# A change to a kernel

A Trainium2 kernel in Tile. Each change is traced through the code before it is run; then its result is given, and at the end why.

## The inputs

From the reference program:

~~~python
kernel_name = 'mk_adj_ffn_d2_adj_256_383f1e'
~~~

The reference program's inputs, by name, type and shape:

~~~text
x: float32 [3327, 256]
adj: int32 [3327, 3327]
L0_gnn_W: float32 [256, 256]
L0_gnn_b: float32 [256]
L0_ffn_gate_w: float32 [256, 16]
L0_ffn_gate_b: float32 [16]
L0_ffn_w1: float32 [16, 256, 512]
L0_ffn_w2: float32 [16, 256, 512]
L0_ffn_w3: float32 [16, 512, 256]
L1_gnn_W: float32 [256, 256]
L1_gnn_a: float32 [512]
L1_ffn_router_w1: float32 [256, 128]
L1_ffn_router_b1: float32 [128]
L1_ffn_router_w2: float32 [128, 6]
L1_ffn_router_b2: float32 [6]
L1_ffn_expert_w1: float32 [6, 256, 256]
L1_ffn_expert_b1: float32 [6, 256]
L1_ffn_expert_w2: float32 [6, 256, 256]
L1_ffn_expert_b2: float32 [6, 256]
L1_ffn_expert_w3: float32 [6, 256, 256]
L1_ffn_expert_b3: float32 [6, 256]
~~~

## The kernel

This version passes the check below. Parts that the changes do not touch are left out, as marked.

~~~python
from contextlib import ExitStack, contextmanager, nullcontext
import concourse.bass as bass
import concourse.tile as tile
from concourse import mybir
from concourse.ap import dram_disjoint_views
from concourse.masks import make_identity, make_upper_triangular
from concourse._compat import with_exitstack
F32 = mybir.dt.float32
I32 = mybir.dt.int32
BF16 = mybir.dt.bfloat16
F32R = mybir.dt.float32r
DRAM = bass.MemoryType.DRAM
AF = mybir.ActivationFunctionType
OP = mybir.AluOpType
AX = mybir.AxisListType
PSUM = bass.MemoryType.PSUM
P = 128
# ... lines 18 to 46 left out
):
    nc = tc.nc
    N, D = x.shape
    E0, _, H0 = ffn0_w1.shape
    E1, _, H1 = ffn1_w1.shape
    RH = router_w1.shape[1]
    KD = D // P
    NT = -(-N // P)
    NP = NT * P
    NF = N // P
    BT = 4
    CHUNKS = [list(range(t, min(t + BT, NT))) for t in range(0, NT, BT)]
    GRAPH = [CHUNKS[:3]]
    while sum(map(len, GRAPH)) < len(CHUNKS):
        c = sum(map(len, GRAPH))
        GRAPH.append(CHUNKS[c : c + (2 if len(CHUNKS) - c > 2 else 1)])
    DL = D - 1
    assert RH == P and D == KD * P
    def rows(t):
        return min(P, N - t * P)
# ... lines 67 to 73 stand in the diff
    MASK = len(GRAPH[0]) * BT * P
    NE = sum(map(len, GRAPH[0]))
# ... lines 76 to 82 stand in the diff
    assert EARLY1 < LATE1 and len(LOW) >= len(GRAPH[0])
    LATE0 = USUAL0 - 8
# ... lines 85 to 90 stand in the diff
    work = ctx.enter_context(tc.tile_pool(name="work", bufs=2))
    ps_mm = ctx.enter_context(tc.tile_pool(name="ps_mm", bufs=2, space=PSUM))
    ps_c = [ctx.enter_context(tc.tile_pool(name=f"ps_{c}", bufs=2, space=PSUM)) for c in range(3)]
    xs = keep.tile([P, NT, D], F32, name="xs")
    hd = dram.tile([NP, D], F32, name="hd")
    lists = [
        dram.tile([E * NP + 2 * P, 3], I32, name=f"list{i}") for i, E in enumerate((E0, E1))
    ]
    views = [dram_disjoint_views(li[:, :], 2 * NT) for li in lists]
    hd_of = dram_disjoint_views(hd[:, :], 2)
    xd = dram.tile([NP + P, D], F32, name="xd")
    xd_of = dram_disjoint_views(xd[:, :], 2)
    xe = dram.tile([NP + P, D], F32, name="xe")
    zd = dram.tile([2 * NP, D], F32, name="zd")
    *zviews, zd_low = dram_disjoint_views(zd[:, :], 2 * SLOTS1 + 1)
    def row_bc(v, name, t=None):
        n = v.shape[0]
        t = const.tile([P, n], F32, name=name) if t is None else t
        nc.scalar.dma_start(t, bass.AP(tensor=v.tensor, offset=v.offset, ap=[[0, P], [1, n]]))
# ... lines 110 to 118 left out
    ones = const.tile([P, P], F32, name="ones")
    nc.vector.memset(ones, 1.0)
    ones_h = const.tile([P, P], BF16, name="ones_h")
# ... lines 122 to 124 left out
    def iota(name, shape, pattern, base, mult, dtype=F32):
# ... lines 126 to 129 left out
    later = []
    rev = iota("rev", [P, BT, E0], [[0, BT], [-1, E0]], E0, 0)
    start_e = iota("start_e", [P, BT, E0], [[0, BT], [NP, E0]], 0, 0)
    def slot_numbers(name, size, back):
        t = const.tile([P, 4], F32, name=name)
        nc.gpsimd.iota(t[:, 0:2], pattern=[[-back, 2]], base=0, channel_multiplier=1, allow_small_or_imprecise_dtypes=True)
        nc.gpsimd.iota(t[:, 2:3], pattern=[[0, 1]], base=0, channel_multiplier=size, allow_small_or_imprecise_dtypes=True)
        later.append(lambda: nc.vector.tensor_scalar(t[:, 3:4], t[:, 0:1], float(back), None, op0=OP.is_lt))
        return t
    slot_p = slot_numbers("slot_p", P, 2)
    slot_p1 = slot_numbers("slot_p1", S1, 3)
    odd = const.tile([P, 1], F32, name="odd")
    nc.gpsimd.iota(odd.bitcast(I32), pattern=[[0, 1]], base=0, channel_multiplier=1)
    halves = const.tile([P, 2], F32, name="halves")
    def halves_later():
        nc.vector.tensor_scalar(odd.bitcast(I32), odd.bitcast(I32), 1, None, op0=OP.bitwise_and)
# ... lines 146 to 151 stand in the diff
        nc.gpsimd.iota(where, pattern=[[P, NT], [0, 2], [0, 3]], base=0, channel_multiplier=1)
        wheres.append(where)
    nc.gpsimd.iota(wheres[1][:, :, :, 0], pattern=[[2 * P, NT], [1, 2]], base=0, channel_multiplier=2)
    none = const.tile([P, 1], F32, name="none")
    some = const.tile([P, 1], F32, name="some")
    def none_later():
        nc.vector.tensor_scalar(none, slot_p[:, 0:1], float(N - NF * P), None, op0=OP.is_ge)
        nc.vector.tensor_scalar(some, none, -1.0, 1.0, op0=OP.mult, op1=OP.add)
        nc.vector.tensor_scalar(none, none, float(FAR), None, op0=OP.mult)
    later.append(none_later)
    small = {}
    def operands():
        for i, w in enumerate((gnn0_wt, gnn1_w)):
            small[f"w{i}"] = (by_chunk(w, f"w{i}t", w0[1][i][:, :, :D]), row_bc(w[DL, :], f"w{i}r", w0[1][i][:, 0, D : 2 * D]))
        small["gw"], small["gb"] = by_chunk(gate_w, "gw"), row_bc(gate_b, "gb")
        small["a"] = row_bc(gnn1_a[D:], "a_bc")
        small["rw1"] = by_chunk(router_w1, "rw1")
        small["rb1"] = const.tile([P, 1], F32, name="rb1")
        nc.scalar.dma_start(small["rb1"], router_b1.rearrange("(p o) -> p o", o=1))
        small["rw2"] = const.tile([P, E1], F32, name="rw2")
# ... lines 172 to 175 left out
    def free_places():
        spare = [w.rearrange("p a b -> p (a b)" if len(w.shape) == 3 else "p a b c -> p (a b c)") for w in w0[0]]
        for i, li in enumerate(lists):
# ... lines 179 to 187 left out
            for t, to, base, step in pieces:
                nc.gpsimd.memset(t, 0)
                at = t[:, :, 0]
# ... lines 191 to 202 left out
    last = {}
    under_way = {"list": [], "slot": []}
    def few_under_way(kind, ins):
        names = under_way[kind]
        if len(names) >= 4:
            tc.add_manual_dep(ins.ins, names[-4], mybir.DependencyInfo(mybir.DependencyClass.Sync, mybir.DependencyReason.DATA))
        names.append(ins.ins.name)
        return ins
    def rsqrt(v, n):
        r = work.tile([P, BT], F32, name="ln_rstd")[:, :n]
        nc.vector.tensor_scalar(r.bitcast(I32), v.bitcast(I32), 1, None, op0=OP.arith_shift_right)
# ... lines 214 to 221 left out
    def norm(ts, gpsimd=False):
        n = len(ts)
        st = work.tile([P, BT, 6], F32, name="ln_st")
# ... lines 225 to 242 left out
    def dispatch(blk, logits, E, rows_of, seen, second_softmax):
        n, t0 = len(blk), blk[0]
        def col(name):
            return work.tile([P, BT], F32, name=name)[:, :n]
        def full(name):
            return work.tile([P, BT, E0], F32, name=name)[:, :n, :E]
# ... lines 249 to 259 left out
        v, hot = [], []
# ... lines 261 to 280 left out
        nc.vector.tensor_tensor(took, hot[0], hot[1], op=OP.add)
# ... lines 282 to 284 left out
        ps = ps_mm.tile([P, 512], F32, name="mm")
# ... lines 286 to 291 left out
        at = full("t_at")
        nc.vector.tensor_tensor(at, pos, start_e[:, :n, :E], op=OP.add)
        sums = work.tile([P, E0], BF16, name="t_sums")[:, :E]
        with nc.allow_low_precision("counts up to the number of tiles"):
            nc.vector.tensor_reduce(sums, took.rearrange("p t e -> p e t"), AX.X, OP.add)
        if not second_softmax and t0 <= HEAD[-1][-1] < t0 + n:
            head = work.tile([P, E0], BF16, name="t_head", bufs=1)
            with nc.allow_low_precision("counts up to the number of tiles"):
                nc.vector.tensor_reduce(head, took[:, : HEAD[-1][-1] + 1 - t0, :].rearrange("p t e -> p e t"), AX.X, OP.add)
            nc.vector.tensor_tensor(seen_head, seen, head, op=OP.add)
        nc.vector.tensor_tensor(seen, seen, sums, op=OP.add)
        if second_softmax and blk is LOW[-1]:
            nc.vector.tensor_copy(seen_low, seen)
        idx = work.tile([P, 2, BT], I32, name="t_idx")
        for i in range(2):
            nc.vector.tensor_tensor(hot[i], hot[i], at, op=OP.mult)
            nc.vector.tensor_reduce(v[i], hot[i], AX.X, OP.add)
            if blk[-1] >= NF:
                nc.vector.tensor_scalar(v[i][:, n - 1 :], v[i][:, n - 1 :], none, None, op0=OP.max)
# ... lines 311 to 322 stand in the diff
        if low is not None:
            nc.tensor.matmul(ps[:, E : 2 * E], ones_h, low, start=True, stop=True)
        def small(name, w=E, dtype=F32):
# ... lines 326 to 332 stand in the diff
        if mixed:
            nc.vector.tensor_copy(d.rearrange(by_turn, h=2), nt.rearrange(by_half, h=2))
        else:
            nc.vector.tensor_copy(d[:, :E], nt)
        if taken is not None:
            nc.vector.tensor_tensor(d[:, :E], d[:, :E], taken, op=OP.subtract)
        if low is not None:
            lim = small("s_lim", G)
            for i in range(G // E):
                nc.vector.tensor_tensor(lim[:, i * E : (i + 1) * E], ps[:, E : 2 * E], start_e[:, 0, :E], op=OP.add)
        if finals:
            at0 = small("s_at0", G)
            nc.vector.scalar_tensor_tensor(at0[:, :E], taken, float(size), start_e[:, 0, :E], op0=OP.mult, op1=OP.add)
            nc.vector.tensor_scalar(d[:, E:], d[:, :E], 1.0, None, op0=OP.min)
            nc.vector.tensor_tensor(d[:, :E], d[:, :E], d[:, E:], op=OP.subtract)
            nc.vector.scalar_tensor_tensor(at0[:, E:], d[:, :E], float(size), at0[:, :E], op0=OP.mult, op1=OP.add)
        nc.vector.tensor_tensor_scan(end, ones[:, :G], d, 0.0, op0=OP.mult, op1=OP.add)
        le, hot, es = small("s_le", G + 1), small("s_hot", G), small("s_es", 2)
        number, place = slot_p[:, 0:2], slot_p[:, 2:3]
# ... lines 352 to 387 left out
        second = small("s_second", 2)
# ... lines 389 to 396 left out
        if first:
            own = small("s_own")
            nc.vector.tensor_copy(own, d)
        nc.vector.tensor_tensor(d, end, d, op=OP.subtract)
        if first:
            had = small("s_had")
            if mixed:
                nc.vector.tensor_scalar(had, end, end[:, E - 1 : E], float(first), op0=OP.subtract, op1=OP.add)
            else:
                nc.vector.tensor_scalar(had, d, -1.0, float(first), op0=OP.mult, op1=OP.add)
            nc.vector.tensor_scalar(had, had, 0.0, None, op0=OP.max)
            nc.vector.tensor_tensor(had, had, own, op=OP.min)
            if mixed:
                nc.vector.tensor_copy(own.rearrange(by_half, h=2), had.rearrange(by_turn, h=2))
                had = own
        if taken is not None and not finals:
            nc.vector.tensor_tensor(d, d, taken, op=OP.subtract)
        if mixed:
            nc.vector.scalar_tensor_tensor(d.rearrange(by_turn, h=2), end.rearrange(by_turn, h=2), float(size),
                                           start_e[:, 0, :E].rearrange(by_half, h=2), op0=OP.mult, op1=OP.add)
        else:
            nc.vector.scalar_tensor_tensor(d, d, -float(size), at0 if finals else start_e[:, 0, :E], op0=OP.mult, op1=OP.add)
        nc.vector.tensor_tensor(hot, hot, d, op=OP.mult)
        at = small("s_at", 1)
        nc.vector.tensor_reduce(at, hot, AX.X, OP.add)
        nc.vector.scalar_tensor_tensor(at, le[:, G:], float(E * NP), at, op0=OP.mult, op1=OP.add)
        out = small("s_out", 5, I32)
        nc.vector.tensor_scalar(out[:, 3:4], le[:, G:], -1.0, 1.0, op0=OP.mult, op1=OP.add)
        nc.vector.tensor_copy(out[:, 0:1], es[:, 0:1])
        nc.vector.tensor_scalar(out[:, 1:2], at, place, float(E * NP), op0=OP.add, op1=OP.min)
        if low is not None:
            bad = work.tile([P, 1], BF16, name="s_bad", bufs=1)
            nc.vector.tensor_scalar(at, at, place, second[:, 0:1], op0=OP.add, op1=OP.is_lt)
            nc.vector.tensor_scalar(bad, slot_p[:, 0:1], float(late), at, op0=OP.is_ge, op1=OP.mult)
            early["bad"] = bad
# ... lines 432 to 437 stand in the diff
        nc.vector.tensor_tensor(table[:, 3:4], table[:, 3:4], ps[:, 0:1], op=OP.add)
        nc.vector.tensor_scalar(table[:, 3:4], table[:, 3:4], 1.0, None, op0=OP.min)
        nc.vector.tensor_scalar(table[:, 4:5], table[:, 3:4], -1.0, 1.0, op0=OP.mult, op1=OP.add)
    def asked(table, s):
        with in_order(), ExitStack() as behind:
            for name in ("slot", "dve", "act", "pool"):
                behind.enter_context(tc.issue_after(last[name].ins))
            _, (is_one,) = nc.values_load_multi_w_load_instructions(table[s : s + 1, 3:4], min_val=0, max_val=1, bass_reorder=False)
            tc.mark_branch_hint_location(f"more{s}", "LikelyTaken", [e.engine for e in (nc.tensor, nc.vector, nc.scalar, nc.gpsimd, nc.sync)])
        return is_one, f"more{s}"
    @contextmanager
    def more(is_one, label):
        last.clear()
        under_way["slot"].clear()
        with tc.If(is_one > 0, label=label, preferred_fallthrough_block=True):
            yield
        last.clear()
        under_way["slot"].clear()
    def in_order():
        return tc.issue_after(last["who"].ins) if "who" in last else nullcontext()
    def expert(table, s, E):
        with in_order():
            return (nc.sync.value_load(table[s : s + 1, 0:1], min_val=0, max_val=E - 1),
                    nc.sync.value_load(table[s : s + 1, 2:3], min_val=0, max_val=1))
    def load(tile_, source, which):
        e, new = which
        last["who"] = nc.sync.dma_start(tile_, source(bass.ds(e, 1)), cond=new, bounds_check="skip_entire_dma")
    def places(table, s, E, rows_of, size):
        who = io.tile([P, size // P, 3], I32, name="who", bufs=16)
        with in_order():
# ... lines 468 to 473 stand in the diff
        for h in range(n):
            last["pool"] = nc.gpsimd.indirect_dma_start(
                out=xg[:, h, :], out_offset=None, in_=of,
                in_offset=bass.IndirectOffsetOnAxis(ap=who[:, h, 1:2], axis=0),
            )
            if n > 1:
                few_under_way("slot", last["pool"])
        return xg
    def bank(c, shape):
        return ps_c[c].tile(shape, F32, name=f"acc{c}") if c >= 0 else ps_mm.tile(shape, F32, name="mm")
    def turned(xg, c):
        n = xg.shape[1]
        ps = bank(c, [P, KD, n * P])
        with tc.issue_after(last["slot"].ins) if "slot" in last else nullcontext():
            for h in range(n):
                for k in range(KD):
                    nc.tensor.transpose(ps[:, k, h * P : (h + 1) * P], xg[:, h, k:D:KD], ident)
# ... lines 491 to 501 stand in the diff
            last["z"] = nc.gpsimd.indirect_dma_start(
                out=zviews[n * s + h], out_offset=bass.IndirectOffsetOnAxis(ap=who[:, h, 0:1], axis=0),
                in_=y[:, h, :], in_offset=None, bounds_check=2 * NP - 1, oob_is_err=False,
            )
            few_under_way("slot", last["z"])
            if s < LATE1:
                z_ready.append(last["z"].ins.name)
    def weight(who, h):
        return who.bitcast(F32)[:, h, 2:3]
    z_ready = []
    def results(blk, zp, low=None, z=None):
        n, t0 = len(blk), blk[0]
        z = zp.tile([P, BT, 2, D], F32, name="z") if z is None else z
        of, case = (zd, {}) if low is None else (zd_low, dict(cond=low, bounds_check="skip_entire_dma"))
        ins = nc.sync.dma_start(z[:, :n], of[2 * t0 * P : 2 * (t0 + n) * P, :].rearrange("(t p k) d -> p t k d", p=P, k=2), **case)
        if low is not None:
            for name in z_ready:
                tc.add_manual_dep(ins.ins, name, mybir.DependencyInfo(mybir.DependencyClass.Sync, mybir.DependencyReason.DATA))
# ... lines 520 to 524 left out
    def stored(engine, blk, z):
        full = [t for t in blk if t < NF]
# ... lines 527 to 529 left out
        for lo, hi in last_rows() if blk[-1] >= NF else ():
# ... lines 531 to 555 left out
        mask = group_tile(big, F32R, "big", g, ce)
# ... lines 557 to 560 left out
    def extended(w, r, name, pool):
        t = pool.tile([P, KD, D + 1], F32, name=name)
        nc.vector.tensor_tensor(t[:, :, :D], w, r[:, None, :].to_broadcast([P, KD, D]), op=OP.subtract)
        nc.vector.memset(t[:, : KD - 1, D:], 0.0)
        nc.vector.tensor_scalar(t[:, KD - 1, D:], slot_p[:, 0:1], float(P - 1), None, op0=OP.is_equal)
        return t
    def store(blk):
        to, x_ = stream([t for t in blk if t < NF], of_chunk(xd_of, blk))
        with tc.issue_after(last["h"].ins):
            nc.scalar.dma_start(to, x_)
            for lo, hi in last_rows() if blk[-1] >= NF else ():
                nc.scalar.dma_start(xd_of[1][NF * P + lo : NF * P + hi, :], xs[lo:hi, NF, :])
    def in_turn(those):
        now, those = those[:2], those[2:]
        while now:
            for i, one in enumerate(list(now)):
                try:
                    next(one)
                    yield
                except StopIteration:
                    now.remove(one)
# ... lines 582 to 591 stand in the diff
        return groups + ([[NF]] if NF < NT else [])
# ... lines 593 to 599 stand in the diff
                    r = rows(t)
                    ps = ps_mm.tile([P, D + 1], F32, name="mm")
                    for k in range(KD):
                        nc.tensor.matmul(ps[:r], aT[:, k, i * P : i * P + r], wx[:, k, :],
                                         start=(k == 0), stop=(k == KD - 1))
                    rden = work.tile([P, 1], F32, name="rden", bufs=4)
                    nc.vector.reciprocal(rden[:r], ps[:r, D:])
                    update(t, r, ps, rden)
                    if i == 1:
                        yield
                yield
                h = norm(blk)
                if name == "0":
                    store(blk)
                nc.scalar.dma_start(of_chunk(hd_of, blk)[t0 * P : (t0 + n) * P, :].rearrange("(t p) d -> p t d", p=P), h[:, :n, :])
                yield
                hT = tmp.tile([P, KD, BT * P], F32, name="aT")
                for k in range(KD):
                    ps = ps_mm.tile([P, BT * P], F32, name="mm")
# ... lines 619 to 623 left out
            post, left = iter(()), 0
            head = ready[0][0] if ready else 0
            ready = ready or [[t] for t in CHUNKS[0][:2]] + [CHUNKS[0][2:]] + CHUNKS[1:]
            for b, block in enumerate(GRAPH):
# ... lines 628 to 668 left out
                for c, blk in enumerate(block):
                    w = min(BT * P, (block[-1][-1] + 1) * P - block[c][0] * P, N - block[c][0] * P)
                    aT = tmp.tile([P, KD, BT * P], F32, name="aT")
# ... lines 672 to 674 left out
                post, left = in_turn([finish(*p) for p in parts]), steps * len(parts)
# ... lines 676 to 678 left out
        ps = ps_mm.tile([P, BT * P], F32, name="mm")
# ... lines 680 to 686 left out
    seen0 = keep.tile([P, E0], BF16, name="seen0")
    nc.vector.memset(seen0, 0.0)
    seen_head = keep.tile([P, E0], BF16, name="seen_head")
# ... lines 690 to 692 left out
    def prepare0(y, g):
        full = [t for t in g if t < NF]
# ... lines 695 to 707 left out
            last["lo"] = nc.vector.tensor_tensor(y[:, t, 1, :DL], h[:, i, :DL], y[:, t, 0, :DL].bitcast(F32),
                                                 op=OP.subtract)
# ... lines 710 to 732 left out
            ps = ps_mm.tile([P, KD, P], F32, name="mm")
# ... lines 734 to 745 left out
    def operands_early():
        with tc.issue_after(last["h"].ins):
            operands()
        with tc.issue_after(last["lo"].ins):
            for do in later:
                do()
    class Later:
        def __init__(self, i):
            self.i = i
        def __getitem__(self, at):
            return wx[self.i][at]
    NC0 = H0 // P
    stage = ctx.enter_context(ExitStack())
    io = stage.enter_context(tc.tile_pool(name="io", bufs=3))
    wts = stage.enter_context(tc.tile_pool(name="wts", bufs=1))
    w0 = [
        (
            wts.tile([P, KD, H0], F32, name=f"w1_{b}"),
            wts.tile([P, KD, H0], F32, name=f"w2_{b}"),
            wts.tile([P, NC0 // 2, 2, D], F32, name=f"w3_{b}"),
        )
# ... lines 767 to 772 stand in the diff
            who[s] = places(early["table"], s, E0, lists[0], P)
    WB, BB = 3 * 2 * H1, 3 * 2 * H1 + D
    w1d = dram.tile([E1, P, BB + 2 * 2], F32, name="w1d")
    packs = []
    for e in range(E1):
        packs += [(w1d[e, :, i * 2 * H1 : (i + 1) * 2 * H1], w[e].rearrange("(p k) h -> p (k h)", k=2))
                  for i, w in enumerate((ffn1_w1, ffn1_w2, ffn1_w3))]
        packs += [(w1d[e, :, WB:BB], bass.AP(tensor=ffn1_b3.tensor, offset=ffn1_b3.offset + e * D, ap=[[0, P], [1, D]]))]
        packs += [(w1d[e, :, BB + 2 * i : BB + 2 * i + 2], b[e].rearrange("(p c) -> p c", c=2))
                  for i, b in enumerate((ffn1_b1, ffn1_b2))]
    assert 4 * 3 >= len(REST)
    for t in range(0, NT + 1, 6):
# ... lines 785 to 804 stand in the diff
        if s >= EARLY0 + 4 and packs:
            with tc.issue_after(silu.ins):
                nc.scalar.dma_start(*packs.pop(0))
        last["silu"], last["hid"] = silu, nc.vector.tensor_mul(hid, hid, ps[1])
# ... lines 809 to 844 stand in the diff
                xT[s + 1] = turned(xg[s + 1], 1 if s + 1 < EARLY0 else -1)
            if first <= s < end:
                hid[s] = hidden0(s, xT.pop(s))
            if not first and s == end - 1:
                spare = const.tile([P, 1], F32, name="spare")
                nc.scalar.activation(spare, half[:, 0:1], AF.Exp, bias=hid[s][:, 0, 0:1], scale=0.0)
            if first <= s - 1:
                out0(s - 1, who[s - 1], hid.pop(s - 1))
            if not first:
# ... lines 854 to 859 stand in the diff
    def loaded1(g):
        of, x_ = stream(g, xd)
        with in_order():
            nc.sync.dma_start(x_, of)
    def added1(g):
        of, x_ = stream(g, xe)
        nc.gpsimd.dma_start(x_, of, accum_op=OP.add)
    def weighted1(y, g, h):
        n = len(g)
        er = work.tile([P, BT], F32, name="er")
        for i in range(n):
            prod = work.tile([P, D], F32, name="upd")
            nc.vector.scalar_tensor_tensor(prod, h[:, i, :], 1.0, wx["a"], op0=OP.mult, op1=OP.mult,
                                           accum_out=er[:, i : i + 1])
        w = work.tile([P, BT], F32, name="w")
# ... lines 875 to 877 left out
        nc.vector.tensor_tensor(cols[:, :, 1, DL], w[:, :n], cols[:, :, 0, DL].bitcast(F32), op=OP.subtract)
# ... lines 879 to 887 left out
    def head1(i):
# ... lines 889 to 894 left out
        if i in (4, 5, 6, 7):
            with tc.issue_after(last["silu"].ins), tc.issue_after(last["hid"].ins):
                if i % 2 == 0:
                    early["h"] = norm(HEAD[i // 2 - 2])
                else:
                    weighted1(pools1[0], HEAD[i // 2 - 2], early["h"])
    def graph1_ahead(i):
        with in_order():
            a = load_adj(pools1[1], GRAPH[0], groups_of(GRAPH[0])[i])
        if i < AHEAD:
            ahead1[1][0, i] = mask_of(a, pools1[2], GRAPH[0], groups_of(GRAPH[0])[i], 0.0, OP.not_equal)
        else:
            ahead1[0][0, i] = a
    slots0(0, USUAL0)
    assert not packs
    with more(*early["more"]):
        slots0(USUAL0, SLOTS0)
        for g in HEAD:
# ... lines 913 to 918 stand in the diff
        nc.vector.tensor_scalar(slope[:r], rden[:r], LEAKY_SLOPE, None, op0=OP.mult)
        nc.scalar.activation(o[:r], ps[:r, :D], AF.Copy, scale=slope[:r])
        nc.vector.scalar_tensor_tensor(o[:r], ps[:r, :D], rden[:r], o[:r], op0=OP.mult, op1=OP.max)
# ... lines 922 to 928 stand in the diff
        nc.scalar.activation(rh[:, : n * P], ps[:, : n * P], AF.Relu, bias=small["rb1"])
        yield
        logits = choose(n, [rh], [small["rw2"]], E1, small["rb2"])
        yield
        yield from dispatch(blk, logits, E1, views[1], seen1, True)
        yield
    stage = ctx.enter_context(ExitStack())
    NC1 = H1 // P
    io = stage.enter_context(tc.tile_pool(name="io1", bufs=2))
    wts = stage.enter_context(tc.tile_pool(name="wts1", bufs=1))
    w1s = [wts.tile([P, BB + 2 * 2], F32, name=f"v_{b}") for b in range(3)]
    def routed1():
        early["table"], early["had"] = slot_table(E1, seen1, S1, slot_p1, first=EARLY1)
        for s in range(EARLY1):
            who[s] = places(early["table"], s, E1, lists[1], S1)
    def weights1(s, i):
        return w1s[s % 3][:, i * 2 * H1 : (i + 1) * 2 * H1].rearrange("p (k h) -> p k h", k=2)
    def layer1(s, i, src):
        ps = bank(2 if s < EARLY1 or i == 0 else 1, [P, NC1, S1])
        dst = io.tile([P, NC1, S1], F32, name=f"h{i}")
        w = weights1(s, i)
        for c in range(NC1):
            for k in range(2):
                ins = nc.tensor.matmul(ps[:, c, :], w[:, k, c : H1 : NC1], src[:, k, :], start=(k == 0), stop=(k == 1))
                if i == 1:
                    last["slot"] = ins
            last["act"] = nc.scalar.activation(dst[:, c, :], ps[:, c, :], AF.Relu,
                                 bias=w1s[s % 3][:, BB + 2 * i + c : BB + 2 * i + c + 1])
        return dst
    def out1(s, who, h2):
        ps = bank(1 if s < EARLY1 else 0, [P, 2, D])
        w = weights1(s, 2)
        for h in range(2):
            for c in range(NC1):
# ... lines 963 to 969 stand in the diff
    who = {}
    graph("1", prepare1, 0.0, OP.not_equal, wx[1], update1, after1, 8, routed1, pools=pools1, ahead=ahead1, ready=list(REST))
    graph1.close()
    table1 = slot_table(E1, seen1, S1, slot_p1, taken=early["had"], low=seen_low, late=LATE1 - EARLY1, finals=True)
    def table1_of(s):
        return (early["table"], s) if s < EARLY1 else (table1, s - EARLY1)
    xg, xT, h1, h2, zs = {}, {}, {}, {}, {}
    def slots1(first, end):
        for s in range(first - 3, end + 1):
            if first <= s - 1 < end:
                out1(s - 1, who[s - 1], h2.pop(s - 1))
            if first <= s + 2 < end:
                load(w1s[(s + 2) % 3], lambda e: w1d[e].rearrange("o p w -> p (o w)"), expert(*table1_of(s + 2), E1))
            known = EARLY1 if s < EARLY1 - 2 else end
            for i in range(max(who, default=-1) + 1, min(s + 5, known)):
                who[i] = places(*table1_of(i), E1, lists[1], S1)
            for i in range(max(xg, default=-1) + 1, min(s + 4, known)):
                xg[i] = rows_in(who[i], hd_of[0][: NE * P, :] if i < EARLY1 else hd[:, :])
            if first <= s < end:
                h2[s] = layer1(s, 1, h1.pop(s))
            if first <= s + 1 < end:
                h1[s + 1] = layer1(s + 1, 0, xT.pop(s + 1))
            if first <= s + 2 < end:
# ... lines 993 to 999 stand in the diff
                with in_order():
                    early["low"] = nc.sync.value_load(table1_of(USUAL1)[0][USUAL1 - EARLY1 : USUAL1 - EARLY1 + 1, 4:5], min_val=0, max_val=1)
            if not first and s == LATE1 + 2:
                early["more"] = asked(*table1_of(USUAL1))
            if not first and 0 <= s - LATE1 < len(LOW):
                results(LOW[s - LATE1], tail, early["low"], zs[s - LATE1])
            if not first and 0 <= s - LATE1 - 2 < len(LOW):
                summed(LOW[s - LATE1 - 2], zs[s - LATE1 - 2])
                stored(nc.sync, LOW[s - LATE1 - 2], zs.pop(s - LATE1 - 2))
    tail = ctx.enter_context(tc.tile_pool(name="tail", bufs=len(CHUNKS)))
    slots1(0, USUAL1)
    with more(*early["more"]):
        slots1(USUAL1, SLOTS1)
# ... lines 1013 to 1032 left out
def kernel(**inputs):
# ... lines 1034 to 1038 left out
    for name, source, transposed in _INS:
# ... lines 1040 to 1042 left out
        args.append(nc.dram_tensor(f"in_{name}", a.shape, mybir.dt.from_np(a.dtype), kind="ExternalInput").ap())
    shape = np.asarray(inputs["x"]).shape
    args.append(nc.dram_tensor("out_x", shape, F32, kind="ExternalOutput").ap())
# ... lines 1046 to 1049 left out
~~~

## The check

Each version is built for the chip and then run in the instruction-level simulator with its race detector on. The run must end, and the outputs must be finite and agree with the reference within bounds. A version can fail by a data race, a semaphore race, a deadlock, NaN or inf, wrong values, a read of memory that it has not written, or a refusal by the build. The simulator fills memory that was never written with NaN and refuses most reads of bytes that still belong to an earlier tile. Tile gives a tile its slot at its first write; tiles of one tag take their slots in the order in which the code first writes them, while other ready work may be reordered; a deadlock over slots is found when the kernel is built.

## Change 1, to the kernel above

~~~diff
--- before.py
+++ after.py
@@ -67,7 +67,9 @@
     def last_rows():
         n = N - NF * P
         return [(lo, hi) for lo, hi in ((0, n // 16 * 16), (n // 16 * 16, n)) if lo < hi]
-    SLOTS0 = (2 * N - E0) // P + E0
+    H = P // 2
+    FULL0 = 2 * N // P
+    HALVES0 = max((2 * N - E0) // H + E0 - 2 * FULL0, E0)
     S1 = 2 * P
     SLOTS1 = (2 * N - E1) // S1 + E1
     FAR = 1 << 20
@@ -76,7 +78,8 @@
     assert NE <= NF
     EARLY0 = -(-(2 * NE * P - E0 * (P - 1)) // P)
     EARLY1 = -(-(2 * NE * P - E1 * (S1 - 1)) // S1)
-    USUAL0 = min(SLOTS0, int(2 * N / P + E0 / 2 + (E0 / 12) ** 0.5))
+    PAIRS0 = min(-(-HALVES0 // 2), -(-(int(2 * N / H + E0 / 2 + (E0 / 12) ** 0.5) - 2 * FULL0) // 2))
+    USUAL0 = FULL0 + PAIRS0
     USUAL1 = min(SLOTS1, int(2 * N / S1 + E1 / 2 + (E1 / 12) ** 0.5))
     LATE1 = USUAL1 - E1
     LOW = CHUNKS[: 4 * len(CHUNKS) // 7]
@@ -85,6 +88,11 @@
     HEAD = [CHUNKS[0], CHUNKS[1][: BT // 2]]
     REST = [list(range(t, min(t + 2, NT))) for t in range(HEAD[-1][-1] + 1, NT, 2)]
     assert 2 * EARLY0 < LATE0
+    PAIR_AT = [2 * EARLY0 + 4 + (LATE0 - 2 * EARLY0 - 4) * k // PAIRS0 for k in range(PAIRS0)]
+    PAIR_AT += range(USUAL0, USUAL0 + -(-HALVES0 // 2) - PAIRS0)
+    SLOTS0 = PAIR_AT[-1] + 1 if len(PAIR_AT) > PAIRS0 else USUAL0
+    def full0(s):
+        return s - sum(p < s for p in PAIR_AT)
     const = ctx.enter_context(tc.tile_pool(name="const", bufs=1))
     keep = ctx.enter_context(tc.tile_pool(name="keep", bufs=1))
     dram = ctx.enter_context(tc.tile_pool(name="dram", bufs=1, space=DRAM))
@@ -146,6 +154,22 @@
         nc.vector.tensor_copy(odd, odd.bitcast(I32))
         nc.vector.tensor_scalar(halves, slot_p[:, 0:2], odd, 0.5, op0=OP.subtract, op1=OP.mult)
     later.append(halves_later)
+    slot_h = const.tile([P, 4], F32, name="slot_h")
+    half_i = const.tile([P, 2], F32, name="half_i")
+    odd_h, halves_h = const.tile([P, 1], F32, name="odd_h"), const.tile([P, 2], F32, name="halves_h")
+    def slot_h_later():
+        t = work.tile([P, 2], I32, name="s_odd", bufs=1)
+        nc.vector.tensor_copy(half_i, slot_p[:, 0:1].to_broadcast([P, 2]))
+        nc.vector.tensor_copy(half_i[:, 1:2], odd)
+        nc.vector.tensor_scalar(slot_h[:, 0:1], half_i[:, 0:1], odd, 0.5, op0=OP.subtract, op1=OP.mult)
+        nc.vector.tensor_scalar(slot_h[:, 0:1], slot_h[:, 0:1], float(FULL0 - EARLY0), None, op0=OP.add)
+        nc.vector.tensor_scalar(slot_h[:, 1:2], slot_h[:, 0:1], -2.0, None, op0=OP.add)
+        nc.vector.memset(slot_h[:, 2:], 1.0)
+        nc.vector.tensor_copy(t[:, 0:1], slot_h[:, 0:1])
+        nc.vector.tensor_scalar(t[:, 0:1], t[:, 0:1], 1, None, op0=OP.bitwise_and)
+        nc.vector.tensor_copy(odd_h, t[:, 0:1])
+        nc.vector.tensor_scalar(halves_h, slot_h[:, 0:2], odd_h, 0.5, op0=OP.subtract, op1=OP.mult)
+    later.append(slot_h_later)
     wheres = []
     for i in range(2):
         where = const.tile([P, NT, 2, 3], I32, name=f"where{i}")
@@ -311,12 +335,13 @@
             nc.vector.tensor_copy(idx[:, i, :n], v[i])
         for j in range(n):
             for i in range(2):
-                few_under_way("list", nc.gpsimd.indirect_dma_start(
+                last["list"] = few_under_way("list", nc.gpsimd.indirect_dma_start(
                     out=rows_of[2 * (t0 + j) + i],
                     out_offset=bass.IndirectOffsetOnAxis(ap=idx[:, i, j : j + 1], axis=0),
                     in_=where[:, t0 + j, i, :], in_offset=None, bounds_check=E * NP - 1, oob_is_err=False,
                 ))
-    def slot_table(E, seen, size, slot_p, first=None, taken=None, two=False, low=None, late=None, finals=False):
+    def slot_table(E, seen, size, slot_p, first=None, taken=None, two=False, low=None, late=None, finals=False,
+                   odd=odd, halves=halves, up=None):
         G = 2 * E if finals else E
         ps = ps_mm.tile([P, 512], F32, name="mm")
         nc.tensor.matmul(ps[:, :E], ones_h, seen, start=True, stop=True)
@@ -326,7 +351,7 @@
             return work.tile([P, w], dtype, name=name + ("e" if first else ""), bufs=1)
         end, d = small("s_end", G), small("s_d", G)
         nt = small("s_nt", E, I32)
-        nc.vector.tensor_scalar(nt, ps[:, :E], float(0 if first else size - 1), None, op0=OP.add)
+        nc.vector.tensor_scalar(nt, ps[:, :E], float(0 if first else size - 1 if up is None else up), None, op0=OP.add)
         nc.vector.tensor_scalar(nt, nt, size.bit_length() - 1, None, op0=OP.arith_shift_right)
         mixed = bool(first) and E == E0
         by_half, by_turn = "p (h e) -> p e h", "p (e h) -> p e h"
@@ -432,6 +457,45 @@
         nc.vector.tensor_scalar(at, es[:, 0:1], es[:, 1:2], None, op0=OP.not_equal)
         nc.vector.tensor_tensor(out[:, 2:3], at, slot_p[:, 3:4], op=OP.max)
         return (out, had) if first else out
+    def halves_table(E, seen, taken):
+        of_full = slot_table(E, seen, P, slot_h, taken=taken, two=True, odd=odd_h, halves=halves_h, up=H - 1)
+        ps = ps_mm.tile([P, 512], F32, name="mm")
+        nc.tensor.matmul(ps[:, :E], ones_h, seen, start=True, stop=True)
+        def small(name, w=E, dtype=F32):
+            return io.tile([P, w], dtype, name="h_" + name, bufs=1)
+        full, own, n = small("full"), small("own"), small("n", E, I32)
+        for t, more_, bits in ((own, H - 1, 6), (full, H - 1, 7)):
+            nc.vector.tensor_scalar(n, ps[:, :E], float(more_), None, op0=OP.add)
+            nc.vector.tensor_scalar(n, n, bits, None, op0=OP.arith_shift_right)
+            nc.vector.tensor_copy(t, n)
+        assert H == 64
+        nc.vector.scalar_tensor_tensor(own, full, -2.0, own, op0=OP.mult, op1=OP.add)
+        left, k = small("left", 1), small("k", 1)
+        end, le, hot = small("end"), small("le", E + 1), small("hot")
+        nc.vector.tensor_tensor(hot, full, taken, op=OP.subtract)
+        nc.vector.tensor_reduce(left, hot, AX.X, OP.add)
+        nc.vector.tensor_scalar(left, left, -float(FULL0 - EARLY0), 0.0, op0=OP.add, op1=OP.max)
+        nc.vector.scalar_tensor_tensor(k, left, -2.0, half_i[:, 0:1], op0=OP.mult, op1=OP.add)
+        nc.vector.tensor_tensor_scan(end, ones[:, :E], own, 0.0, op0=OP.mult, op1=OP.add)
+        nc.vector.memset(le[:, 0:1], 1.0)
+        nc.vector.tensor_scalar(le[:, 1:], end, k, None, op0=OP.is_le)
+        e, at, is_full, of = small("e", 1), small("at", 1), small("is_full", 1), small("of", 2)
+        nc.vector.tensor_reduce(e, le[:, 1:], AX.X, OP.add)
+        nc.vector.tensor_scalar(e, e, float(E - 1), None, op0=OP.min)
+        nc.vector.tensor_tensor(hot, le[:, :E], le[:, 1:], op=OP.subtract)
+        nc.vector.scalar_tensor_tensor(full, full, float(P), start_e[:, 0, :E], op0=OP.mult, op1=OP.add)
+        nc.vector.tensor_tensor(hot, hot, full, op=OP.mult)
+        nc.vector.tensor_reduce(at, hot, AX.X, OP.add)
+        nc.vector.scalar_tensor_tensor(at, le[:, E:], float(E * NP), at, op0=OP.mult, op1=OP.add)
+        nc.vector.tensor_scalar(is_full, k, 0.0, None, op0=OP.is_lt)
+        nc.vector.tensor_copy(of, of_full[:, 0:2])
+        nc.vector.scalar_tensor_tensor(of[:, 1:2], half_i[:, 1:2], float(H), of[:, 1:2], op0=OP.mult, op1=OP.add)
+        out = small("out", 5, I32)
+        for i, t in enumerate((e, at)):
+            nc.vector.tensor_tensor(of[:, i : i + 1], of[:, i : i + 1], t, op=OP.subtract)
+            nc.vector.scalar_tensor_tensor(out[:, i : i + 1], of[:, i : i + 1], is_full, t, op0=OP.mult, op1=OP.add)
+        nc.vector.tensor_scalar(out[:, 3:4], le[:, E:], -1.0, 1.0, op0=OP.mult, op1=OP.add)
+        return out
     def or_any(table, bad):
         ps = ps_mm.tile([P, 512], F32, name="mm")
         nc.tensor.matmul(ps[:, 0:1], ones_h, bad, start=True, stop=True)
@@ -468,6 +532,15 @@
             at = nc.sync.value_load(table[s : s + 1, 1:2], min_val=0, max_val=E * NP)
         last["who"] = nc.sync.dma_start(who, rows_of[bass.ds(at, size), :].rearrange("(h p) w -> p h w", p=P))
         return who
+    def half_places(table, h, E, rows_of):
+        who = io.tile([P, 1, 3], I32, name="who", bufs=16)
+        second = io.tile([H, 3], I32, name="second", bufs=2)
+        for i in range(2):
+            with in_order():
+                at = nc.sync.value_load(table[h + i : h + i + 1, 1:2], min_val=0, max_val=E * NP)
+            for t in (who[i * H : (i + 1) * H, 0, :], second)[: i + 1]:
+                last["who"] = nc.sync.dma_start(t, rows_of[bass.ds(at, H), :])
+        return who, second
     def rows_in(who, of):
         n = who.shape[1]
         xg = io.tile([P, n, D], F32, name="xg", bufs=5 if n == 1 else 3)
@@ -491,11 +564,14 @@
         xT = io.tile([P, KD, n * P], F32, name="xT")
         nc.scalar.copy(xT, ps)
         return xT
-    def rows_added(who, y, to):
-        nc.gpsimd.indirect_dma_start(
-            out=to, out_offset=bass.IndirectOffsetOnAxis(ap=who[:, 0, 0:1], axis=0),
-            in_=y, in_offset=None, compute_op=OP.add,
-        )
+    def rows_added(s, who, y, to):
+        with tc.issue_after(last["list"].ins) if 2 <= s < EARLY0 else nullcontext():
+            for lo, hi in ((0, H), (H, P)) if s in PAIR_AT else ((0, P),):
+                at = seconds.pop(s)[:, 0:1] if lo else who[:hi, 0, 0:1]
+                nc.gpsimd.indirect_dma_start(
+                    out=to, out_offset=bass.IndirectOffsetOnAxis(ap=at, axis=0),
+                    in_=y[lo:hi, :], in_offset=None, compute_op=OP.add,
+                )
     def rows_out(s, who, y):
         n = who.shape[1]
         for h in range(n):
@@ -582,10 +658,12 @@
                     now += those[:1]
                     those = those[1:]
     AHEAD = 3
+    tmps = {}
     def graph_pools(name, st):
         y = st.enter_context(tc.tile_pool(name=f"y{name}", bufs=1, side="right")).tile([P, NT, 2, D], F32R, name=f"y{name}")
-        return y, *(st.enter_context(tc.tile_pool(name=f"{n}{name}", bufs=b, side="right"))
-                    for n, b in (("adjs", AHEAD), ("big", AHEAD), ("tmp", 4)))
+        return y, *(st.enter_context(tc.tile_pool(name=f"{n}{name}", bufs=AHEAD, side="right")) for n in ("adjs", "big"))
+    def graph_tmp(name, st):
+        return st.enter_context(tc.tile_pool(name=f"tmp{name}", bufs=4 + int(name), side="right"))
     def groups_of(block):
         group = MASK // columns(block)[3]
         groups = [list(range(g, min(g + group, NF))) for g in range(0, NF, group)]
@@ -593,7 +671,8 @@
     def graph(name, prepare, value, op, wx, update, after, steps, routed, between=None, pools=None, ahead=(), ready=None):
         adj_ahead, masks_ahead = ahead or ({}, {})
         with ExitStack() as st:
-            y, adjs, big, tmp = pools or graph_pools(name, st)
+            y, adjs, big, tmp = pools or (*graph_pools(name, st), graph_tmp(name, st))
+            tmps[name] = tmp
             def finish(blk, aT):
                 n, t0 = len(blk), blk[0]
                 for i, t in enumerate(blk):
@@ -767,6 +846,7 @@
         for b in range(2)
     ]
     early = {}
+    seconds = {}
     def routed0():
         early["table"], early["had"] = slot_table(E0, seen0, P, slot_p, first=EARLY0)
         for s in range(EARLY0):
@@ -785,20 +865,30 @@
         n = min(6, NT + 1 - t)
         packs.insert(0, (xe[t * P : (t + n) * P, :].rearrange("(t p) d -> p t d", p=P),
                          zrow[:, None, :].to_broadcast([P, n, D])))
+    wp = []
+    hidden_of = lambda w, e: w[e].rearrange("o (p k) h -> p (o k) h", k=KD)
+    out_of = lambda w, e: w[e].rearrange("o (a p b) d -> p (o a) b d", p=P, b=2)
+    def weights0(s):
+        return wp if s in PAIR_AT else [w0[full0(s) % 2]] * 2
     def load0_hidden(s, which):
         for i, w in enumerate((ffn0_w1, ffn0_w2)):
-            load(w0[s % 2][i], lambda e: w[e].rearrange("o (p k) h -> p (o k) h", k=KD), which)
+            load(weights0(s)[0][i], lambda e: hidden_of(w, e), which)
     def load0_out(s, which):
-        load(w0[s % 2][2], lambda e: ffn0_w3[e].rearrange("o (a p b) d -> p (o a) b d", p=P, b=2), which)
+        load(weights0(s)[0][2], lambda e: out_of(ffn0_w3, e), which)
+    def load0_half(p, i, j):
+        with in_order():
+            e = nc.sync.value_load(early["halves"][2 * p + j : 2 * p + j + 1, 0:1], min_val=0, max_val=E0 - 1)
+        last["who"] = nc.sync.dma_start(wp[j][i], (hidden_of if i < 2 else out_of)((ffn0_w1, ffn0_w2, ffn0_w3)[i], bass.ds(e, 1)))
     def hidden0(s, xT):
         ps = []
-        for w in w0[s % 2][:2]:
+        for i in range(2):
             q = bank(2 if s < EARLY0 or s % 2 else 1, [P, NC0, P])
             for c in range(NC0):
-                for k in range(KD):
-                    h0 = (c // 2) * 2 * P + c % 2
-                    nc.tensor.matmul(q[:, c, :], w[:, k, h0 : h0 + 2 * P - 1 : 2], xT[:, k, :],
-                                     start=(k == 0), stop=(k == KD - 1))
+                h0 = (c // 2) * 2 * P + c % 2
+                for j, (lo, hi) in enumerate(((0, H), (H, P)) if s in PAIR_AT else ((0, P),)):
+                    for k in range(KD):
+                        nc.tensor.matmul(q[:, c, lo:hi], weights0(s)[j][i][:, k, h0 : h0 + 2 * P - 1 : 2], xT[:, k, lo:hi],
+                                         start=(k == 0), stop=(k == KD - 1))
             ps.append(q)
         hid = io.tile([P, NC0, P], F32, name="hid", bufs=2)
         silu = nc.scalar.activation(hid, ps[0], AF.Silu)
@@ -809,36 +899,48 @@
         last["act"], last["dve"] = last["silu"], last["hid"]
         return hid
     def out0(s, who, hid):
-        w3 = w0[s % 2][2]
         ps = bank(1 if s < EARLY0 else 0, [P, 512])
         for c in range(NC0):
-            last["slot"] = nc.tensor.matmul(ps[:, :D], hid[:, c, :], w3[:, c // 2, c % 2, :],
-                                            start=(c == 0), stop=(c == NC0 - 1))
+            for j, (lo, hi) in enumerate(((0, H), (H, P)) if s in PAIR_AT else ((0, P),)):
+                last["slot"] = nc.tensor.matmul(ps[lo:hi, :D], hid[:, c, lo:hi], weights0(s)[j][2][:, c // 2, c % 2, :],
+                                                start=(c == 0), stop=(c == NC0 - 1))
         y = io.tile([P, D], F32, name="y", bufs=4)
         nc.vector.tensor_scalar(y, ps[:, :D], weight(who, 0), None, op0=OP.mult)
-        rows_added(who, y, xd_of[0] if s < EARLY0 else xd if s < LATE0 else xe)
+        rows_added(s, who, y, xd_of[0] if s < EARLY0 else xd if s < LATE0 else xe)
     who = {}
     graph("0", prepare0, 1.0, OP.is_equal, Later(0), update0, after0, 7, routed0, (operands_early, derived, derived_late))
-    table0 = slot_table(E0, seen0, P, slot_p, taken=early["had"], two=True, low=seen_head, late=LATE0 - EARLY0)
+    table0 = slot_table(E0, seen0, P, slot_p, taken=early["had"], two=True, low=seen_head, late=full0(LATE0) - EARLY0, up=H - 1)
     def table0_of(s):
-        return (early["table"], s) if s < EARLY0 else (table0, s - EARLY0)
+        return (early["table"], s) if s < EARLY0 else (table0, full0(s) - EARLY0)
     xg, xT, hid, which = {}, {}, {}, {}
     def slots0(first, end):
         for s in range(first - 4, end + 1):
             if not first and s >= 2 * EARLY0 and s % 5 == 0 and s // 5 - AHEAD_AT < 2 * AHEAD:
                 graph1_ahead(s // 5 - AHEAD_AT)
+            if not first and s == EARLY0 + 3:
+                with tc.issue_after(last["hid"].ins):
+                    early["halves"] = halves_table(E0, seen0, early["had"])
             if not first and s == 2 * EARLY0:
-                or_any(table0, early["bad"])
+                or_any(early["halves"], early["bad"])
             if not first and s == end - 4:
-                early["more"] = asked(*table0_of(end))
-            if first <= s + 1 < end:
+                early["more"] = asked(early["halves"], 2 * PAIRS0)
+            if first <= s + 1 < end and s + 1 not in PAIR_AT:
                 which[s + 1] = expert(*table0_of(s + 1), E0)
                 load0_hidden(s + 1, which[s + 1])
-            if first <= s < end:
+            if first <= s < end and s not in PAIR_AT:
                 load0_out(s, which.pop(s))
             known = EARLY0 if s < EARLY0 - 3 else end
             for i in range(max(who, default=-1) + 1, min(s + 6, known)):
-                who[i] = places(*table0_of(i), E0, lists[0], P)
+                if i in PAIR_AT:
+                    who[i], seconds[i] = half_places(early["halves"], 2 * PAIR_AT.index(i), E0, lists[0])
+                else:
+                    who[i] = places(*table0_of(i), E0, lists[0], P)
+            for p, at in enumerate(PAIR_AT):
+                if first <= at < end:
+                    gap = at - max(first - 1, PAIR_AT[p - 1] if p else at - 5)
+                    for n in range(6):
+                        if s == at - gap + 1 + n * (gap - 1) // 6:
+                            load0_half(p, n // 2, n % 2)
             for i in range(max(xg, default=-1) + 1, min(s + 5, known)):
                 xg[i] = rows_in(who[i], hd_of[0][: NE * P, :] if i < EARLY0 else hd[:, :])
             if first <= s + 1 < end:
@@ -854,6 +956,10 @@
                 head1(s - LATE0)
     graph1 = ctx.enter_context(ExitStack())
     pools1 = graph_pools("1", graph1)
+    halves_ = ExitStack()
+    wph = halves_.enter_context(tc.tile_pool(name="wph", bufs=1, side="right"))
+    wp += [[wph.tile([P, KD, H0], F32, name=f"p1_{b}"), wph.tile([P, KD, H0], F32, name=f"p2_{b}"),
+            wph.tile([P, NC0 // 2, 2, D], F32, name=f"p3_{b}")] for b in range(2)]
     ahead1 = {}, {}
     AHEAD_AT = -(-2 * EARLY0 // 5)
     assert 5 * (AHEAD_AT + 2 * AHEAD) < USUAL0
@@ -913,6 +1019,8 @@
             added1(g)
             weighted1(pools1[0], g, norm(g))
     stage.close()
+    halves_.close()
+    pools1 += graph_tmp("1", graph1),
     def update1(t, r, ps, rden):
         o = work.tile([P, D], F32, name="upd")
         slope = work.tile([P, 1], F32, name="slope", bufs=4)
@@ -922,7 +1030,7 @@
         nc.vector.tensor_tensor(xs[:r, t, :], xs[:r, t, :], o[:r], op=OP.add)
     def after1(blk, hT):
         n = len(blk)
-        rh = work.tile([P, BT * P], F32, name="rh")
+        rh = tmps["1"].tile([P, KD, BT * P], F32, name="aT")[:, 0, :]
         ps = ps_mm.tile([P, BT * P], F32, name="mm")
         for k in range(KD):
             nc.tensor.matmul(ps[:, : n * P], small["rw1"][:, k, :], hT[:, k, : n * P], start=(k == 0), stop=(k == KD - 1))
@@ -963,7 +1071,7 @@
                 nc.tensor.matmul(ps[:, h, :], h2[:, c, h * P : (h + 1) * P], w[:, c, :],
                                  start=(c == 0), stop=(c == NC1 - 1))
         y = io.tile([P, 2, D], F32, name="y", bufs=4)
-        last["dve"] = nc.vector.tensor_tensor(y, ps, w1s[s % 3][:, None, WB:BB].to_broadcast([P, 2, D]), op=OP.add)
+        last["dve"] = last["y"] = nc.vector.tensor_tensor(y, ps, w1s[s % 3][:, None, WB:BB].to_broadcast([P, 2, D]), op=OP.add)
         for h in range(2):
             nc.vector.tensor_scalar(y[:, h, :], y[:, h, :], weight(who, h), None, op0=OP.mult)
         rows_out(s, who, y)
@@ -993,7 +1101,8 @@
                 xT[s + 2] = turned(xg[s + 2], 1 if s + 2 < EARLY1 else -1)
             if not first and 0 <= s - LATE1 + len(LOW) < len(LOW):
                 z = zs[s - LATE1 + len(LOW)] = tail.tile([P, BT, 2, D], F32, name="z")
-                nc.vector.memset(z, 0.0)
+                with tc.issue_after(last["y"].ins):
+                    nc.vector.memset(z, 0.0)
             if not first and s == LATE1 - 4:
                 or_any(table1, early["bad"])
             if not first and s == LATE1 - 2:
~~~

### Trace

1. The hunks in order.
 - Slot constants: `H = 64`, `FULL0`, `HALVES0`, `PAIRS0`, `PAIR_AT`, new `SLOTS0`, `full0`.
 - New const tiles `slot_h`, `half_i`, `odd_h`, `halves_h`, filled by `slot_h_later`.
 - `last["list"]` is recorded, and `slot_table` gains `odd`, `halves`, `up`.
 - `halves_table` is new: io tags `h_*` and one `mm` bank.
 - `half_places` is new: tag `who` (16 slots) and tag `second` (2 slots).
 - `rows_added` splits into two scatters for a pair.
 - The tmp pool is opened separately and is larger for graph 1.
 - Added: `seconds`, `weights0`, `load0_half`, tiles `wp`, and split matmuls in `hidden0` and `out0`.
 - `slots0` is rescheduled, with new closes and tmp allocation after it.
 - `rh` moves to tag `aT`, and `last["y"]` orders the z memset.

2. Arithmetic of `halves_table`. `own = (n+63)>>6`, `full = (n+63)>>7`, then `own - 2*full`. For n=130: own 3, full 1, one half. For n=200: own 4, full 2, no half. For n=128: own 2, full 1, no half. A leftover of 1 to 64 rows becomes one half and a larger leftover becomes a full slot. When full slots exceed `FULL0`, `left` converts each to two halves through `k = h - 2*left`, and `float(H)*half_i[:,1]` advances the second by 64 rows. Inactive rows get `at = E*NP`, and lists have `E*NP + 2*P` rows, so 64 rows from there are inside. The counts close. How `slot_table(two=True)` uses `place` stands in left out lines, so the `1.0` in `slot_h[:, 2:]` cannot be judged.

3. Who writes the new operands? `half_i`, `slot_h` and `odd_h` are written in `slot_h_later`, appended after `halves_later`, which makes `odd` a float first. Column 2 of the halves `out` is never written, but the readers take columns 0, 1 and 3, with column 4 written in `or_any`. Closed.

4. PSUM in `out0`. For a pair, each `c` issues matmuls to `ps[0:64]` and `ps[64:128]`, both with `start` at c=0. Could the second start clear the first group's bits? The Trainium skill's PSUM page says that the clearing covers the bank only in the quadrants written. The two outputs are quadrants 0-1 and 2-3, so interleaving is sound. In `hidden0` both column halves share quadrants, but the k loop of one group finishes before the next start. A cleared bit loses no data. Closed.

5. Offsets of the second scatter. `y[64:128]` takes its offsets from `second[:, 0:1]`, which starts at partition 0 and has 64 rows. `half_places` at i=1 writes both `who[64:128]` and `second` from the same `at`. Contents agree.

6. Lifetime of `second` (`bufs=2`). It is first written in `half_places`, reached when `i < s+6`, thus at s = i-5 in steady state. Its reader is `rows_added(i)`, in step s = i+1. Three pairs must therefore not be within about six slots. How close do pairs get?

7. Sizes are taken here from the printed assertions. `4 * 3 >= len(REST)` with `HEAD` ending at tile 5 limits NT to 30, so FULL0 is at most 60. NE is 12 tiles.
 - With E0=8, EARLY0 = ceil((3072-1016)/128) = 17 and AHEAD_AT = 7. The assertion `5 * (AHEAD_AT + 2 * AHEAD) < USUAL0` needs 65 below USUAL0, which the old formula bounds at about 64 and the new one at 63. It does not fit.
 - With E0=16, EARLY0 = ceil(1040/128) = 9, AHEAD_AT = 4, and 50 is below USUAL0, which fits.
 - E0=32 makes EARLY0 negative.
 Among the usual expert counts E0 is 16. This is inferred.

8. Pairs for E0=16. Let f = 2N/64 - 2*FULL0, between 0 and 2. HALVES0 is 16 when f is below 1.25 and 17 otherwise, giving 8 or 9 pairs in all. PAIRS0 is ceil(int(f+9.15)/2): 5, or 6 when f is at least 1.85. The remainder is always at least 3. In the usual part with FULL0=60, LATE0=57 and PAIR_AT is 22, 29, 36, 43, 50, spaced by 7. Only two `second` tiles are needed at a time, so that part closes.

9. The remainder is `PAIR_AT += range(USUAL0, ...)`: U, U+1, U+2, adjacent. The call is `slots0(USUAL0, SLOTS0)` with SLOTS0 at least U+3. By hand:
 - s=U-4: `range(U, min(U+2, end))` calls `half_places` for U and U+1. Both `second` slots are filled.
 - s=U-3: `half_places` for U+2. Its DMA into a third `second` needs slot 0, released only after `rows_added(U)`.
 - s=U: for pair U, `gap = U - max(U-1, PAIR_AT[p-1]) = 1`. All six `n` give s == U, so all weight loads of U come here.
 - s=U+1: `out0(U)` and `rows_added(U)` pop and read `second` of U.

10. Can the weight loads of U overtake the waiting DMA? `half_places` sets `last["who"]` to the DMA into `second` of U+2. Later `load0_half` does its `value_load` inside `in_order()`, which is `tc.issue_after(last["who"].ins)`, on the same sync queue. The load of U therefore stays behind the third `second` write. `hidden0(U)` and `out0(U)` read `wp`, which those loads fill, and `rows_added(U)` needs that `y`. The cycle is: third `second` write, release of U's `second`, `rows_added(U)`, `out0(U)`, loads of U, third `second` write. `more` clears `last` only at its edges, so it does not break the chain inside. Whether the branch is taken does not matter, since its body is built in any case.

11. A second fault in the same section: at s=U+1, `load0_half` for U+1 writes `wp[j][2]` before `out0(U)` in the code, and `out0(U)` reads that tile. Pair U would use the output weights of U+1. Spaced pairs escape, because with gap 7 the loads n=4 and 5 come at prev+5 and prev+6. This matters only at run time when the branch is taken.

12. The other hunks. `wp` is single and unconditional, and `full0(s) % 2` keeps the old parity for full slots. `rh` on tag `aT` adds a user to a pool with five slots and has the same bytes per row as one k plane of it. The `last["y"]` edge only orders a memset after an earlier vector instruction. The SBUF total with `wph` cannot be formed, since many tiles are left out.

13. Weighing. The cycle over tag `second` comes first, because it is met while the kernel is built, on every schedule, given three adjacent overflow pairs. The misplaced load would follow as wrong values only if the overflow ran. The remaining doubt is the inferred E0 and the unseen space total. The forecast is a deadlock over slots at build.

Verdict before the run: it deadlocks (chance of passing: 14 in 100).

### Result

The version deadlocked.

~~~text
DeadlockException: Deadlock detected!
Tile s_le_10768 (needed by I-10779, InstMemset from kernel.py::417) is waiting for a slot of tag 's_le' (without tag= or offset=, a tile's tag is its name) of pool 'work' (bufs=1); all of that tag's slots are held by s_le_3691.
Tile s_out_3731 (needed by I-3732, InstTensorScalarPtr from kernel.py::449) is waiting for a slot of tag 's_out' (without tag= or offset=, a tile's tag is its name) of pool 'work' (bufs=1); all of that tag's slots are held by s_out_2802.
If the tiles on a line above must be live at the same time, raise bufs= for their tag or give some of them another tag.
  line 1155, in kernel: with tile.TileContext(nc) as tc:
~~~

## Trying a fix

The second line of the message is the root: `s_out_3731` waits while `s_out_2802` holds the only slot of `s_out`. `table0` is likely the holder: every `expert` and `places` call for a full slot reads it until `slots0` ends. At `s == EARLY0 + 3` `halves_table` calls `slot_table` again, which wants the same tag; the pairs need that result. So `s_le_3691` is not released, and `s_le_10768`, likely of `table1`, waits behind it. The set-off is the `of_full = slot_table(...)` line. The repair lets both results live, so only the second one gets its own tag. The same slip stands at tag `second`, by steps 9 and 10: adjacent overflow pairs need one slot each. Step 11's early load of output weights is moved behind `out0(s - 1)`.

~~~diff
--- before.py
+++ after.py
@@ -446,5 +446,5 @@
         nc.vector.tensor_reduce(at, hot, AX.X, OP.add)
         nc.vector.scalar_tensor_tensor(at, le[:, G:], float(E * NP), at, op0=OP.mult, op1=OP.add)
-        out = small("s_out", 5, I32)
+        out = small("s_outh" if slot_p is slot_h else "s_out", 5, I32)
         nc.vector.tensor_scalar(out[:, 3:4], le[:, G:], -1.0, 1.0, op0=OP.mult, op1=OP.add)
         nc.vector.tensor_copy(out[:, 0:1], es[:, 0:1])
@@ -535,5 +535,5 @@
     def half_places(table, h, E, rows_of):
         who = io.tile([P, 1, 3], I32, name="who", bufs=16)
-        second = io.tile([H, 3], I32, name="second", bufs=2)
+        second = io.tile([H, 3], I32, name="second", bufs=max(2, SLOTS0 - USUAL0))
         for i in range(2):
             with in_order():
@@ -939,5 +939,5 @@
                 if first <= at < end:
                     gap = at - max(first - 1, PAIR_AT[p - 1] if p else at - 5)
-                    for n in range(6):
+                    for n in range(4 if first else 6):
                         if s == at - gap + 1 + n * (gap - 1) // 6:
                             load0_half(p, n // 2, n % 2)
@@ -953,4 +953,7 @@
             if first <= s - 1:
                 out0(s - 1, who[s - 1], hid.pop(s - 1))
+            if first and first <= s < end:
+                for j in range(2):
+                    load0_half(PAIR_AT.index(s), 2, j)
             if not first:
                 head1(s - LATE0)
~~~

The halves call no longer waits for `table0`'s slot, and its result is freed after its copy. Every overflow pair has its own `second` slot, so its weight loads need no earlier release. The output weights of a pair are now written after the last reader of the previous ones. The added tiles are a few words per partition. The risks are the left-out lines that use `slot_h`, the five `aT` slots with `rh` among them, and a race or wrong value that the deadlock hid. Chance of passing: 66 in 100.

The patched version passed the check.

The pass confirms that the build ends and the outputs agree once the own tag for the halves call's result, the larger `second` count and the moved loads are in together; it was not run on a chip. The tag removes the slot cycle that the message names and adds no wait. The `second` count and the moved loads were not tested alone. "every `expert` and `places` call for a full slot reads it until `slots0` ends" is false: slots below `EARLY0` read `early["table"]`, and full slots end at `USUAL0`.

## Why change 1 failed

By Tile's rule a slot frees only after every reader of its tile. The later readers of `table0` stand, through `in_order()`, behind the DMAs of `half_places`, which need `early["halves"]`: that closes the cycle. Before the change the early table's name carried `"e"`, and the reads of `table0` did not depend on `table1`, so one slot sufficed.

On a chip. The build stops while the instructions are being ordered, so no program exists and nothing reaches a chip.

The trace in hindsight. Right outcome, wrong cause: step 13's "The cycle over tag `second` comes first" is false; the message names `s_out` and `s_le`. Step 1's "io tags `h_*` and one `mm` bank" is false for `halves_table`: it also calls `slot_table`, with the `s_*` work tags and a second `mm` tile. Step 2's "stands in left out lines" is only partly true: the printed line that writes `out[:, 1:2]` adds `place`, and what the left-out lines do with `place` before it is not shown. Step 3 checked who writes the table, not whose slot it takes. Step 7's "the new one at 63" is false: the new formula gives at most 62.

Steps 9 and 10 decided the forecast. They rest on E0=16, and their cycle is likely real but no run shows it; the patched version gives each overflow pair its own slot. Step 8's "Only two `second` tiles are needed at a time" overcounts for the spacing of 7 that it assumes: by step 6 a tile is written at s = i-5 and last read at s = i+1, so in code order pairs spaced by 7 need only one, and its conclusion stands. Step 11's early load of `wp[j][2]` holds in the code, was likewise not shown by a run, and is gone in the patched version, where an overflow pair's output weights are loaded after `out0(s - 1)`.

To carry over. When a change calls an existing helper once more, list the tags it allocates with their `bufs=`. Where earlier results, here `table0` in `s_out`, hold all the slots of a tag, check that at least one of them has no reader that waits for the new call, through its data or behind an issue-order chain. A read that stands after the call in the code but does not wait for it closes no cycle.
